# A change to a kernel

A Trainium2 kernel in raw Bass. Each change is traced through the code before it is run; then its result is given, and at the end why.

## The inputs

The reference program's inputs, by name, type and shape:

~~~text
L0_attn_x: float32 [4, 512, 128]
L0_attn_Wqa: float32 [128, 64]
L0_attn_Wqb: float32 [64, 128]
L0_attn_Wkva: float32 [128, 32]
L0_attn_Wkvb: float32 [32, 64]
L0_attn_Wout: float32 [128, 128]
L0_attn_bout: float32 [128]
L0_ffn_wi: float32 [512, 128]
L0_ffn_bi: float32 [512]
L0_ffn_wo: float32 [128, 512]
L0_ffn_bo: float32 [128]
L0_ffn_lora_A: float32 [8, 16, 128]
L0_ffn_lora_B: float32 [8, 512, 16]
L0_ffn_gate_w: float32 [8, 128]
L0_ffn_gate_b: float32 [8]
~~~

## The kernel

This version passes the check below. Parts that the changes do not touch are left out, as marked.

~~~python
from contextlib import ExitStack
import concourse.bass as bass
from concourse import mybir
ALU = mybir.AluOpType
ACT = mybir.ActivationFunctionType
AX = mybir.AxisListType
F32 = mybir.dt.float32
BF16 = mybir.dt.bfloat16
P = 128
LN_EPS = 1e-5
MASKED = -1e30
SLOTS = 8
MAX_ROW = 48
NPOS = 11
MAX_UNITS = 11
EXP_UNITS = 10
MAX_LEAD = 6
FIRST_AT = [(2, 2), (2, 7), (2, 9), (3, 0)]
RELU_AT = [(2, 3), (2, 8), (2, 10), (3, 0)]
SECOND_AT = [(2, 6), (2, 10), (3, 1), (3, 3)]
HIDDEN_AT = [(2, 7), (3, 0), (3, 2), (3, 4)]
DOWN_AT = [(3, 5), (3, 6), (3, 7), (3, 8)]
SETUP_IDENT = 3
SETUP = 9
def max_at(n, g, p):
    if p < MAX_UNITS - MAX_LEAD:
        return n + 1, (g + 1) % 4, p + MAX_LEAD
    return n + 2, (g + 2) % 4, p - (MAX_UNITS - MAX_LEAD)
def max_place(k):
    if k == 0:
        return 0, 0, 4, P
    if k < 3:
        return 1, 2 * (k - 1), 2, 2 * P
    if k < 7:
        return 2, k - 3, 1, 3 * P
    return 3, k - 7, 1, 4 * P
def exp_place(k):
    if k < 4:
        return [(k, 0, 0)]
    if k < 8:
        return [(k - 4, 1, 0), (k - 4, 3, 3 * P)]
    return [(2 * (k - 8), 2, 0), (2 * (k - 8) + 1, 2, 2 * P)]
def bass_preln_attention_moe_lora(nc: bass.Bass, x, w_q, w_kv, w_big, rows, tables, y):
    B, _, T, E = x.shape
    S = T * P
    D = 8
    H = E // D
    G = 4
    HG = H // G
    HK = H + G
    QL = w_q.shape[0]
    KVL = w_kv.shape[0]
    NE = 8
    R = P // NE
    FC = 4
    QKV = (HK + G) * D
    SCALE = float(D) ** -0.5
    assert S == 512 and E == P and HG == 4 and T == 4
    with ExitStack() as ctx:
        def sb(name, shape, dt=F32):
            return ctx.enter_context(nc.sbuf_tensor(name, shape, dt))
        def sem(name):
            return ctx.enter_context(nc.semaphore(name))
# ... lines 64 to 83 left out
        ident_f = sb("ident_f", [P, P])
# ... lines 85 to 116 left out
        att_t = sb("att_t", [P, S])
        x1 = sb("x1", [P, T, E])
# ... lines 119 to 123 left out
        xn2_t = sb("xn2_t", [P, S])
        logit = sb("logit", [P, T, NE])
# ... lines 126 to 132 left out
        gate = sb("gate", [P, T])
        tie = sb("tie", [P, T, NE])
        tmax = sb("tmax", [P, T])
        hot1 = sb("hot1", [P, T, NE])
        hot2 = sb("hot2", [P, T, NE])
        hot_d = sb("hot_d", [P, T, NE])
        u1 = sb("u1", [P, T, NE, R])
        ud = sb("ud", [P, T, NE, R])
        u1_t = sb("u1_t", [P, S])
        ud_t = sb("ud_t", [P, S])
        relu1 = sb("relu1", [P, FC, S])
        hid = sb("hid", [P, FC, S])
        ffn = sb("ffn", [P, T, E])
        gated = sb("gated", [P, T, E])
        y_sb = sb("y_sb", [P, T, E])
        max_ps = ctx.enter_context(nc.psum_tensor("max_ps", [P, 2, S], F32))
        sc_ps = ctx.enter_context(nc.psum_tensor("sc_ps", [P, 2, S], F32))
        pv_ps = ctx.enter_context(nc.psum_tensor("pv_ps", [P, S], F32))
        a_ps = ctx.enter_context(nc.psum_tensor("a_ps", [P, S], F32))
        f_ps = ctx.enter_context(nc.psum_tensor("f_ps", [P, 2, S], F32))
# ... lines 153 to 166 left out
        const_done = sem("const_done")
        a_full = sem("a_full")
        f_full = [sem("f_full0"), sem("f_full1")]
        passed = sem("passed")
        x1_done = sem("x1_done")
        logit_read = sem("logit_read")
        max_full = sem("max_full")
        max_done = sem("max_done")
        sc_full = sem("sc_full")
        exp_done = sem("exp_done")
        masked = sem("masked")
        pv_full = sem("pv_full")
        o_copied = sem("o_copied")
# ... lines 180 to 202 left out
        u_done = sem("u_done")
        ut_done = sem("ut_done")
        relu_done = sem("relu_done")
        hid_done = sem("hid_done")
        ffn_done = sem("ffn_done")
# ... lines 208 to 218 left out
        HEAD_START = [(stats2, 1), (hid_done, FC), (ffn_done, 1), (y_done, 1), (y_out, 16)]
        block = ctx.enter_context(nc.Block())
        def a_jobs(first, last):
            jobs = []
            for g in range(G):
                if not (last and g >= 2):
                    jobs += [("q_t", g), ("k_t", g)]
                if g > 0 and not (last and g == 3):
                    jobs.append(("max_t", g))
                if not (first and g == 0):
                    jobs.append(("out_t", g))
                if g == 0:
                    jobs.append(("max_t", g))
            return jobs
        PRO_JOBS = [("q_t", 0), ("k_t", 0), ("q_t", 1), ("k_t", 1), ("max_t", 0)]
        def a_index(b, name, g=0):
            if isinstance(b, int) and b < 0:
                return PRO_JOBS.index((name, g))
            if isinstance(b, int) and b == B:
                return (len(PRO_JOBS) + len(a_jobs(True, False)) + (B - 2) * len(a_jobs(False, False))
                        + len(a_jobs(False, True)))
            first, last = isinstance(b, int) and b == 0, isinstance(b, int) and b == B - 1
            k = a_jobs(first, last).index((name, g))
            if first:
                return len(PRO_JOBS) + k
            return (b - 1) * len(a_jobs(False, False)) + (len(PRO_JOBS) + len(a_jobs(True, False)) + k)
        def a_previous(b, name, g=0):
            if isinstance(b, int) and b < 0:
                k = PRO_JOBS.index((name, g))
                if k == 0:
                    return qt_done, 0
                return a_reader(*PRO_JOBS[k - 1])
            if isinstance(b, int) and b == B:
                return a_reader("out_t", 4 * B - 2)
            jobs = a_jobs(isinstance(b, int) and b == 0, isinstance(b, int) and b == B - 1)
            k = jobs.index((name, g))
            if k == 0:
                return a_reader("out_t", 4 * b - 2) if not isinstance(b, int) or b else a_reader("max_t", 0)
            before, at = jobs[k - 1]
            return a_reader(before, 4 * b + at + {"q_t": 2, "k_t": 2, "out_t": -1, "max_t": 1}[before])
        def a_reader(name, group):
            return {"q_t": qt_done, "k_t": kt_done, "out_t": att_done, "max_t": maxt_done}[name], group + 1
        F_PREP = [["xn1_t", "qkv1"], ["qkv0"]]
        F_FFN = [["x1", "xn2_t", "logit", "u1_t", "c0", "c0+", "c2", "c2+"],
                 ["att_t", "u", "ud_t", "c1", "c1+", "c3", "c3+", "ffn"]]
        def f_bank(name):
            return 0 if name in F_PREP[0] + F_FFN[0] else 1
        def f_use(b, name):
            bank = f_bank(name)
            if name in F_PREP[bank]:
                ffns = 0 if isinstance(b, int) and b < 2 else b - 2
                preps, k = b, F_PREP[bank].index(name)
            else:
                ffns, k = b, F_FFN[bank].index(name)
                preps = min(b + 3, B) if isinstance(b, int) else b + 3
            return bank, len(F_FFN[bank]) * ffns + (len(F_PREP[bank]) * preps + k)
# ... lines 275 to 291 left out
        def f_reader(b, name):
            if name[0] == "c":
                if name[-1] == "+":
                    return hid_done, FC * (b + 1) + int(name[1]) + 1
                return relu_done, FC * b + int(name[1]) + 1
            return {"xn1_t": (xn1t_done, b + 1), "qkv0": (raw_done, 2 * b + 1), "qkv1": (raw_done, 2 * b + 2),
                    "att_t": (att_t_done, b + 1), "x1": (x1_done, b + 1), "xn2_t": (xn2t_done, b + 1),
                    "u": (u_done, 2 * b + 2), "logit": (logit_read, b + 1), "u1_t": (ut_done, 2 * b + 1),
                    "ud_t": (ut_done, 2 * b + 2), "ffn": (ffn_done, b + 2)}[name]
        def wait_from(eng, semaphore, value):
            if not (isinstance(value, int) and value <= 0):
                eng.wait_ge(semaphore, value)
        def wait_apart(eng, semaphore, value):
            eng.wait_ge(semaphore, value)
            if not isinstance(value, int):
                eng.sem_inc(passed, 1)
        def rotation(t0, t1):
            both = raw[:, t0:t1, 0:HK * D].rearrange("p t (h d) -> p t h d", d=D)
            a, b, cos, sin = (v[:, t0:t1] for v in (rot_a, rot_b, cos_t, sin_t))
            n, h = t1 - t0, D // 2
            return [(a, both, cos.to_broadcast([P, n, HK, D])),
                    (b[:, :, :, 0:h], both[:, :, :, h:D], sin[:, :, :, 0:h].to_broadcast([P, n, HK, h])),
                    (b[:, :, :, h:D], both[:, :, :, 0:h], sin[:, :, :, h:D].to_broadcast([P, n, HK, h]))]
        def rotation_sums(t0, t1):
            return [(rq[:, t0 * H:t1 * H, :].rearrange("p (t h) d -> p t h d", h=H),
                     rot_a[:, t0:t1, 0:H, :], rot_b[:, t0:t1, 0:H, :]),
                    (rk[:, t0 * G:t1 * G, :].rearrange("p (t h) d -> p t h d", h=G),
                     rot_a[:, t0:t1, H:HK, :], rot_b[:, t0:t1, H:HK, :])]
        @block.sync
        def _(sp):
# ... lines 322 to 325 left out
            sp.dma_start(wbig[:, :], w_big).then_inc(big_in, 16)
            sp.dma_start(row_sb[:, :], rows.to_broadcast([P, 2 * E + NE])).then_inc(big_in, 16)
            def load_x(b):
                wait_from(sp, xn1_done, b)
                sp.dma_start(x_sb[:, :, :], x[b]).then_inc(x_in, 16)
            def load_residual(b):
                wait_from(sp, bias_added, b)
                sp.dma_start(x_res[:, :, :], x[b]).then_inc(xres_in, 16)
            def max_rows(n, g):
                sp.wait_ge(maxt_done, n + 1)
                for c in range(2):
                    r = 64 * c + MAX_ROW
                    sp.dma_start(q_t[r:r + 3, g, :, :], max_t[3 * c:3 * c + 3, :, :]).then_inc(max_rows_in, 16)
            def store(b):
                sp.wait_ge(y_done, b + 2)
                sp.dma_start(y[b], y_sb[:, :, :]).then_inc(y_out, 16)
            def step(b, first=False, last=False, load=True):
                for g in range(G):
                    if g == 1:
                        load_residual(b)
                        if load:
                            load_x(b + 2)
                    if not (last and g == 3):
                        max_rows(4 * b + g + 1, (g + 1) % G)
                    if g == 3 and not first:
                        store(b - 1)
# ... lines 352 to 365 left out
            def done(ins):
                nonlocal n_setup
                ins.then_inc(setup, 1)
                n_setup += 1
# ... lines 370 to 386 left out
            def rstd(stats, n, var, ve, out, chain, k, ready):
                wait_apart(pool, stats, n)
                nc.gpsimd.tensor_scalar(ve[:, :], var[:, :, 1], LN_EPS, None, ALU.add).then_inc(chain, 1)
                pool.wait_ge(chain, k)
                nc.gpsimd.tensor_tensor(out[:, :], ve[:, :], neg_half[:, :], ALU.pow).then_inc(ready, 1)
            def rstd1_of(b):
                rstd(stats1, b + 1, mv1, ve1, rstd1, c_pool, 2 * b if not isinstance(b, int) or b else 1, rstd1_done)
            def rotate_products(b):
                pool.wait_ge(raw_done, 2 * b + 2)
                for out, in0, in1 in rotation(0, T):
                    last = nc.gpsimd.tensor_tensor(out, in0, in1, ALU.mult)
                last.then_inc(c_pool, 1)
            def rotate_sums(b):
                pool.wait_ge(c_pool, 2 * b + 1)
                pool.wait_ge(parts_done, 2 * b)
                for out, in0, in1 in rotation_sums(0, T):
                    last = nc.gpsimd.tensor_tensor(out, in0, in1, ALU.add)
                last.then_inc(rope_done, 1)
            def split_rests(b):
                pool.wait_ge(high_done, 2 * b + 1)
                nc.gpsimd.tensor_tensor(rest_q[:, :, :], rq[:, :, :], q_slots[:, :, 0, :], ALU.subtract)\
                  .then_inc(rest_done, 1)
                pool.wait_ge(high_done, 2 * b + 2)
                nc.gpsimd.tensor_tensor(rest_k[:, :, :], rk[:, :, :], k_slots[:, :, 0, 2, :], ALU.subtract)\
                  .then_inc(rest_done, 1)
            def values(b, g0, g1):
                wait_from(pool, pv_full, 4 * b + g1 - 4)
                wait_apart(pool, raw_done, 2 * b + 2)
                v = raw[:, :, HK * D:QKV].rearrange("p t (g d) -> p t g d", d=D)
                nc.gpsimd.tensor_copy(v_aug[:, :, g0:g1, 0:D], v[:, :, g0:g1, :]).then_inc(v_done, 1)
# ... lines 417 to 427 left out
            def add_out_bias(b):
                pool.wait_ge(xres_in, 16 * (b + 1))
                pool.wait_ge(big_in, 32)
                pool.wait_ge(stats2, b + 1)
                nc.gpsimd.tensor_tensor(x_bias[:, :, :], x_res[:, :, :],
                                        bout_row.rearrange("p (o d) -> p o d", o=1).to_broadcast([P, T, E]),
                                        ALU.add).then_inc(bias_added, 1)
            def rstd2_of(b):
                rstd(stats2, b + 2, mv2, ve2, rstd2, c_pool2, b + 1, rstd2_done)
            def step(b, first=False, last=False):
                for g in range(G):
                    n = 4 * b + g
                    if g == 0 and not last:
                        rstd1_of(b + 1)
                    if g == 1 and not first:
                        rstd2_of(b - 1)
                    if g == 1 and not last:
                        rotate_sums(b + 1)
                    clear_later_keys(n, g, 0)
                    if g == 0 and not first:
                        values(b, 3, 4)
                        add_out_bias(b - 1)
                    if g == 1 and not last:
                        split_rests(b + 1)
                    clear_later_keys(n, g, 1)
                    clear_later_keys(n, g, 2)
                    if g == 0 and not last:
                        rotate_products(b + 1)
                    clear_later_keys(n, g, 3)
                    if g == 3 and not last:
                        values(b + 1, 0, 3)
# ... lines 459 to 470 left out
        def _(act):
            def a_read(b, name, g=0):
                act.wait_ge(a_full, a_index(b, name, g) + 1)
            def raw_copy(b, j):
                bank, k = f_use(b, f"qkv{j}")
                act.wait_ge(f_full[bank], k + 1)
                if j == 0:
                    wait_from(act, rope_done, b)
                    wait_from(act, v_done, 2 * b)
                nc.scalar.activation(raw[:, 2 * j:2 * j + 2, :],
                                     f_ps[:, bank, 0:2 * QKV].rearrange("p (t c) -> p t c", t=2), ACT.Copy)\
                  .then_inc(raw_done, 1)
            def k_t_copy(n, step, slot, g):
                a_read(step, "k_t", slot)
                wait_from(act, sc_full, EXP_UNITS * (n - 3))
                nc.scalar.activation(k_t[0:64, g, 0, :], a_bf[0:64, 0:S], ACT.Copy)
                nc.scalar.activation(k_t[64:P, g, 1, :], a_bf[64:P, 0:S], ACT.Copy).then_inc(kt_done, 1)
            def max_t_copy(n, step, slot):
                a_read(step, "max_t", slot)
                wait_from(act, max_rows_in, 32 * n)
                nc.scalar.activation(max_t[:, :, :], a_bf[0:6, :].rearrange("p (a q) -> p a q", a=2), ACT.Copy)\
                  .then_inc(maxt_done, 1)
            def exp_unit(n, g, k):
                if k == 0:
                    wait_from(act, pv_full, n - 1)
                act.wait_ge(sc_full, EXP_UNITS * n + k + 1)
                nc.scalar.activation(probs[:, g % 2, k, :], sc_ps[:, k % 2, :], ACT.Exp, scale=SCALE)\
                  .then_inc(exp_done, 1)
            def o_copy(n):
                act.wait_ge(pv_full, n + 1)
                wait_from(act, att_done, n)
                nc.scalar.activation(o_sb[:, :], pv_ps[:, :], ACT.Copy).then_inc(o_copied, 1)
            def f_copy(b, name, out, ready):
                bank, k = f_use(b, name)
                act.wait_ge(f_full[bank], k + 1)
                nc.scalar.activation(out[:, :], f_ps[:, bank, :], ACT.Copy).then_inc(ready, 1)
            def router_exp(b):
                act.wait_ge(logit_done, b + 1)
                nc.scalar.activation(ex[:, :, :], logit[:, :, :], ACT.Exp).then_inc(ex_done, 1)
            def relu(b, c):
                bank, k = f_use(b, f"c{c}")
                act.wait_ge(f_full[bank], k + 1)
                act.wait_ge(hid_done, FC * (b + 1))
                nc.scalar.activation(relu1[:, c, :], f_ps[:, bank, :], ACT.Relu, bias=bi[:, c:c + 1])\
                  .then_inc(relu_done, 1)
            def ffn_task(b, g, p):
                if (g, p) == (1, 4):
                    f_copy(b, "xn2_t", xn2_t, xn2t_done)
                if (g, p) == (1, 7):
                    router_exp(b)
                if (g, p) == (2, 1):
                    f_copy(b, "u1_t", u1_t, ut_done)
                if (g, p) == (2, 5):
                    f_copy(b, "ud_t", ud_t, ut_done)
                if (g, p) in RELU_AT:
                    relu(b, RELU_AT.index((g, p)))
            def step(b, first=False, last=False):
                for g in range(G):
                    n = 4 * b + g
                    for p in range(NPOS):
                        if p == (7 if g or first else 8) and not (last and g == 3):
                            max_t_copy(n + 1, b, g)
                        if p < EXP_UNITS:
                            exp_unit(n, g, p)
                        if p == 2 and not (last and g >= 2):
                            k_t_copy(n + 2, b, g, (g + 2) % G)
                        if g == 0 and p == 5 and not last:
                            f_copy(b + 1, "xn1_t", xn1_t, xn1t_done)
                        if p == 4 and not (first and g == 0):
                            o_copy(n - 1)
                        if g == 0 and not last:
                            if p == 7:
                                raw_copy(b + 1, 0)
                            if p == 8:
                                raw_copy(b + 1, 1)
                        if not first:
                            ffn_task(b - 1, g, p)
            act.wait_ge(wqkv_ps, 1)
            nc.scalar.activation(wqkv[:, :], max_ps[:, 0, 0:QKV], ACT.Copy).then_inc(wqkv_done, 1)
            f_copy(0, "xn1_t", xn1_t, xn1t_done)
            raw_copy(0, 0)
# ... lines 552 to 566 left out
        def _(dve):
            def norm_stats(xs, st, mv, chain, k, ready):
                for t in range(T):
                    last = nc.vector.bn_stats(st[:, t, :], xs[:, t, :])
                last.then_inc(chain, 1)
                wait_apart(dve, chain, k)
                for t in range(T):
                    last = nc.vector.bn_aggr(mv[:, t, :], st[:, t, :])
                last.then_inc(ready, 1)
            def normalise(xs, mv, rs, out, tiles, ready):
                for t in tiles:
                    last = nc.vector.tensor_scalar(out[:, t, :], xs[:, t, :], mv[:, t, 0:1], rs[:, t:t + 1],
                                                   ALU.subtract, ALU.mult)
                if t == T - 1:
                    last.then_inc(ready, 1)
            def stats1_of(b):
                dve.wait_ge(x_in, 16 * (b + 1))
                norm_stats(x_sb, st1, mv1, c_prep, b + 1, stats1)
            def normalise1(b, half):
                dve.wait_ge(rstd1_done, b + 1)
                wait_from(dve, xn1t_done, b)
                normalise(x_sb, mv1, rstd1, xn1, range(2 * half, 2 * half + 2), xn1_done)
# ... lines 589 to 599 left out
            def high_q(b):
                dve.wait_ge(rope_done, b + 1)
                wait_from(dve, qt_done, 4 * b)
                nc.vector.tensor_copy(q_slots[:, :, 0:3, :], rq[:, :, :].rearrange("p r (o d) -> p r o d", o=1)
                                      .to_broadcast([P, T * H, 3, D])).then_inc(high_done, 1)
            def high_k(b):
                wait_from(dve, kt_done, 4 * b)
                for e in range(2):
                    last = nc.vector.tensor_copy(k_slots[:, :, e, 2:5, :], rk[:, :, :].rearrange("p r (o d) -> p r o d", o=1)
                                                 .to_broadcast([P, T * G, 3, D]))
                last.then_inc(high_done, 1)
            def rests_first():
                dve.wait_ge(high_done, 1)
                nc.vector.tensor_tensor(rest_q[:, :, :], rq[:, :, :], q_slots[:, :, 0, :], ALU.subtract).then_inc(rest_done, 1)
                dve.wait_ge(high_done, 2)
                nc.vector.tensor_tensor(rest_k[:, :, :], rk[:, :, :], k_slots[:, :, 0, 2, :], ALU.subtract).then_inc(rest_done, 1)
            def mid_q(b):
                dve.wait_ge(rest_done, 2 * b + 1)
                nc.vector.tensor_copy(q_slots[:, :, 3:6:2, :], rest_q[:, :, :].rearrange("p r (o d) -> p r o d", o=1)
                                      .to_broadcast([P, T * H, 2, D])).then_inc(mid_done, 1)
            def mid_k(b):
                dve.wait_ge(rest_done, 2 * b + 2)
                for e in range(2):
                    last = nc.vector.tensor_copy(k_slots[:, :, e, 0:6:5, :], rest_k[:, :, :].rearrange("p r (o d) -> p r o d", o=1)
                                                 .to_broadcast([P, T * G, 2, D]))
                last.then_inc(mid_done, 1)
            def low_q(b):
                dve.wait_ge(mid_done, 2 * b + 1)
                nc.vector.tensor_tensor(q_slots[:, :, 4, :], rest_q[:, :, :], q_slots[:, :, 3, :], ALU.subtract)\
                  .then_inc(parts_done, 1)
            def low_k(b):
                dve.wait_ge(mid_done, 2 * b + 2)
                for e in range(2):
                    last = nc.vector.tensor_tensor(k_slots[:, :, e, 1, :], rest_k[:, :, :], k_slots[:, :, e, 0, :], ALU.subtract)
                last.then_inc(parts_done, 1)
            def q_t_copy(n, step, slot, g):
                dve.wait_ge(a_full, a_index(step, "q_t", slot) + 1)
                wait_from(dve, sc_full, EXP_UNITS * (n - 3))
                nc.vector.tensor_copy(q_t[:, g, :, :].rearrange("p a q -> p (a q)"), a_bf[:, :])\
                  .then_inc(qt_done, 1)
            def max_unit(n, g, k):
                t, h0, nh, width = max_place(k)
                dve.wait_ge(max_full, MAX_UNITS * n + k + 1)
                if k == 0:
                    wait_from(dve, max_parts_done, n)
                src = max_ps[:, (g + k) % 2, 0:nh * width].rearrange("p (h k) -> p h k", h=nh)
                nc.vector.tensor_reduce(neg_max[:, t, h0:h0 + nh], src, AX.X, ALU.max, negate=True)\
                  .then_inc(max_done, 1)
# ... lines 648 to 669 left out
            def att_t_copy(b):
                bank, k = f_use(b, "att_t")
                dve.wait_ge(f_full[bank], k + 1)
                nc.vector.tensor_copy(att_t[:, :], f_ps[:, bank, :]).then_inc(att_t_done, 1)
            def residual(b):
                bank, k = f_use(b, "x1")
                dve.wait_ge(f_full[bank], k + 1)
                dve.wait_ge(bias_added, b + 1)
                dve.wait_ge(y_done, b + 1)
                nc.vector.tensor_tensor(x1[:, :, :], f_ps[:, bank, :].rearrange("p (t d) -> p t d", t=T),
                                        x_bias[:, :, :], ALU.add).then_inc(x1_done, 1)
            def stats2_of(b):
                dve.wait_ge(x1_done, b + 1)
                norm_stats(x1, st2, mv2, c_ffn, (ROUTER_CHAIN + 1) * b + 1, stats2)
            def normalise2(b, half):
                dve.wait_ge(rstd2_done, b + 1)
                normalise(x1, mv2, rstd2, xn2, range(2 * half, 2 * half + 2), xn2_done)
            def over(a):
                return a[:, :].rearrange("p (t o) -> p t o", o=1).to_broadcast([P, T, NE])
            ROUTER_CHAIN = 13
            def linked(b, i):
                dve.wait_ge(c_ffn, (ROUTER_CHAIN + 1) * b + (i + 1))
            def link(ins):
                ins.then_inc(c_ffn, 1)
            rank = rank_row.rearrange("p (o e) -> p o e", o=1).to_broadcast([P, T, NE])
            def router_logits(b):
                bank, k = f_use(b, "logit")
                dve.wait_ge(f_full[bank], k + 1)
                nc.vector.tensor_tensor(logit[:, :, :], f_ps[:, bank, 0:T * NE].rearrange("p (t e) -> p t e", t=T),
                                        gate_b_row.rearrange("p (o e) -> p o e", o=1).to_broadcast([P, T, NE]),
                                        ALU.add).then_inc(logit_read, 1)
                dve.wait_ge(logit_read, b + 1)
                link(nc.vector.tensor_reduce(lmax[:, :], logit[:, :, :], AX.X, ALU.max))
                linked(b, 1)
                nc.vector.tensor_tensor(logit[:, :, :], logit[:, :, :], over(lmax), ALU.subtract)\
                  .then_inc(logit_done, 1)
            def router_best(b):
                dve.wait_ge(ex_done, b + 1)
                link(nc.vector.tensor_reduce(top1[:, :], ex[:, :, :], AX.X, ALU.max))
                nc.vector.tensor_reduce(esum[:, :], ex[:, :, :], AX.X, ALU.add)
                linked(b, 2)
                link(nc.vector.tensor_tensor(tie[:, :, :], ex[:, :, :], over(top1), ALU.is_equal))
            def router_ties(b, i):
                linked(b, i)
                link(nc.vector.tensor_tensor(tie[:, :, :], tie[:, :, :], rank, ALU.mult))
                linked(b, i + 1)
                link(nc.vector.tensor_reduce(tmax[:, :], tie[:, :, :], AX.X, ALU.max))
            def router_first(b):
                linked(b, 5)
                link(nc.vector.tensor_tensor(hot1[:, :, :], tie[:, :, :], over(tmax), ALU.is_equal))
                nc.vector.reciprocal(ersum[:, :], esum[:, :])
            def router_others(b):
                linked(b, 6)
                link(nc.vector.scalar_tensor_tensor(out=ex[:, :, :], in0=hot1[:, :, :], scalar=-2.0,
                                                    in1=ex[:, :, :], op0=ALU.mult, op1=ALU.add))
                linked(b, 7)
                link(nc.vector.tensor_reduce(top2[:, :], ex[:, :, :], AX.X, ALU.max))
            def router_next(b):
                linked(b, 8)
                link(nc.vector.tensor_tensor(tie[:, :, :], ex[:, :, :], over(top2), ALU.is_equal))
                link(nc.vector.tensor_tensor(tsum[:, :], top1[:, :], top2[:, :], ALU.add))
            def router_second(b):
                linked(b, 12)
                link(nc.vector.tensor_tensor(hot2[:, :, :], tie[:, :, :], over(tmax), ALU.is_equal))
                nc.vector.tensor_tensor(gate[:, :], tsum[:, :], ersum[:, :], ALU.mult)
                linked(b, 13)
                nc.vector.tensor_tensor(hot_d[:, :, :], hot2[:, :, :], hot1[:, :, :], ALU.subtract).then_inc(hot_done, 1)
            def low_rank(b, expert):
                bank, k = f_use(b, "u")
                dve.wait_ge(f_full[bank], k + 1)
                if expert == 0:
                    linked(b, 6)
                else:
                    dve.wait_ge(hot_done, b + 1)
                out, hot = ((u1, hot1), (ud, hot_d))[expert]
                nc.vector.tensor_tensor(out[:, :, :, :], f_ps[:, bank, :].rearrange("p (t e r) -> p t e r", t=T, e=NE),
                                        hot[:, :, :].rearrange("p t (e o) -> p t e o", o=1)
                                        .to_broadcast([P, T, NE, R]), ALU.mult).then_inc(u_done, 1)
            def hidden(b, c):
                bank, k = f_use(b, f"c{c}+")
                dve.wait_ge(f_full[bank], k + 1)
                nc.vector.scalar_tensor_tensor(out=hid[:, c, :], in0=f_ps[:, bank, :], scalar=neg_bi[:, c:c + 1],
                                               in1=relu1[:, c, :], op0=ALU.max, op1=ALU.add).then_inc(hid_done, 1)
            def add_out_const(b):
                bank, k = f_use(b, "ffn")
                dve.wait_ge(f_full[bank], k + 1)
                nc.vector.tensor_tensor(ffn[:, :, :], f_ps[:, bank, :].rearrange("p (t d) -> p t d", t=T),
                                        out_const[:, :].rearrange("p (o d) -> p o d", o=1).to_broadcast([P, T, E]),
                                        ALU.add).then_inc(ffn_done, 1)
            def output(b):
                dve.wait_ge(ffn_done, b + 2)
                dve.wait_ge(y_out, 16 * (b + 1))
                for t in range(T):
                    last = nc.vector.scalar_tensor_tensor(out=y_sb[:, t, :], in0=ffn[:, t, :], scalar=gate[:, t:t + 1],
                                                          in1=x1[:, t, :], op0=ALU.mult, op1=ALU.add)
                last.then_inc(y_done, 1)
            def ffn_task(b, g, p):
                if (g, p) == (0, 8):
                    att_t_copy(b)
                if (g, p) == (0, 10):
                    residual(b)
                if (g, p) == (1, 0):
                    stats2_of(b)
                if (g, p) == (1, 2):
                    normalise2(b, 0)
                if (g, p) == (1, 3):
                    normalise2(b, 1)
                if (g, p) in ROUTER_AT:
                    task, *args = ROUTER_AT[g, p]
                    task(b, *args)
                if (g, p) in HIDDEN_AT:
                    hidden(b, HIDDEN_AT.index((g, p)))
                if (g, p) == (3, 8):
                    add_out_const(b)
                if (g, p) == (3, 9):
                    output(b)
            def step(b, first=False, last=False):
                for g in range(G):
                    n = 4 * b + g
                    for p in range(NPOS):
                        if p == 5 and not (last and g == 3):
                            split_max(n + 1)
                        if (g, p) == (0, 0) and not last:
                            stats1_of(b + 1)
                        m, place, k = max_at(n, g, p)
                        if not (last and (g == 3 or g == 2 and k < MAX_LEAD)):
                            max_unit(m, place, k)
                        if p == 0 and not (last and g >= 2):
                            q_t_copy(n + 2, b, g, (g + 2) % G)
                        if p == (9 if g else 5) and not (first and g == 0):
                            normalise_att(n - 1, b if g else b - 1, b, g, (g - 1) % G)
                        if not last and (g, p) in PREP_AT:
                            task, *args = PREP_AT[g, p]
                            task(b + 1, *args)
                        if not first:
                            ffn_task(b - 1, g, p)
            ROUTER_AT = {(1, 6): [router_logits], (1, 7): [router_best], (1, 8): [router_ties, 3], (1, 9): [router_first],
                         (1, 10): [low_rank, 0], (2, 0): [router_others], (2, 1): [router_next],
                         (2, 2): [router_ties, 10], (2, 3): [router_second], (2, 4): [low_rank, 1]}
            PREP_AT = {(0, 2): [normalise1, 0], (0, 3): [normalise1, 1], (1, 3): [high_q],
                       (1, 4): [high_k], (1, 7): [mid_q], (1, 8): [mid_k], (1, 9): [low_q], (1, 10): [low_k]}
            stats1_of(0)
            nc.vector.memset(q_parts[:, :, MAX_ROW:], 0.0)
            nc.vector.memset(k_parts[:, :, :, MAX_ROW:MAX_ROW + 3], 1.0)
            nc.vector.memset(k_parts[:, :, :, MAX_ROW + 3:], 0.0)
            normalise1(0, 0)
            normalise1(0, 1)
# ... lines 817 to 847 left out
        def _(pe):
            def a_write(step, name, g=0):
                wait_from(pe, *a_previous(step, name, g))
            def f_write(b, name):
                for semaphore, value in f_previous(b, name):
                    pe.wait_ge(semaphore, value)
                return f_bank(name)
            def project(b, j):
                bank = f_write(b, f"qkv{j}")
                pe.wait_ge(xn1t_done, b + 1)
                for i in range(2):
                    t = 2 * j + i
                    last = nc.tensor.matmul(f_ps[:, bank, i * QKV:(i + 1) * QKV], xn1_t[:, t * P:(t + 1) * P], wqkv[:, :],
                                            start=True, stop=True)
                last.then_inc(f_full[bank], 1)
            def xn1_transpose(b):
                f_transpose(b, "xn1_t", lambda t: xn1[:, t, :], xn1_done, b + 1)
# ... lines 865 to 873 left out
            def k_transpose(b, step, slot, g):
                a_write(step, "k_t", slot)
                pe.wait_ge(parts_done, 2 * b + 2)
                for t in range(T):
                    last = nc.tensor.transpose(a_bf[:, t * P:(t + 1) * P],
                                               k_parts[:, t * G + g, :, :].rearrange("p e r -> p (e r)"), ident_b[:, :])
                last.then_inc(a_full, 1)
# ... lines 881 to 893 left out
            def max_transpose(n, step, slot):
                a_write(step, "max_t", slot)
                pe.wait_ge(max_parts_done, n + 1)
                for pp in range(2):
                    for t in range(T):
                        last = nc.tensor.transpose(a_bf[0:6, pp * S + t * P:pp * S + (t + 1) * P],
                                                   max_parts[:, t, 2 * pp:2 * pp + 2, :].rearrange("p h c -> p (h c)"),
                                                   ident_b[:, :])
                last.then_inc(a_full, 1)
            def exp_unit(n, g, k):
                if k == 0:
                    pe.wait_ge(max_rows_in, 32 * (n + 1))
                wait_from(pe, exp_done, EXP_UNITS * n + k - 1)
                for h, j, col in exp_place(k):
                    last = nc.tensor.matmul(sc_ps[:, k % 2, col:col + S - j * P], k_t[:, g, h % 2, j * P:(j + 1) * P],
                                            q_t[:, g, h // 2, j * P:S], start=True, stop=True)
                last.then_inc(sc_full, 1)
            def weigh_values(n, b, g, k):
                j = (0, 1, 3, 2)[k]
                if k == 0:
                    wait_from(pe, o_copied, n)
                    pe.wait_ge(v_done, 2 * b + (2 if g == G - 1 else 1))
                pe.wait_ge(masked, 4 * n + k + 1)
                for h in range(HG):
                    unit, col = next((u, c) for u in range(EXP_UNITS) for hh, jj, c in exp_place(u) if (hh, jj) == (h, j))
# ... lines 919 to 923 left out
            def out_transpose(n, step, slot):
                a_write(step, "out_t", slot)
                pe.wait_ge(o_copied, n + 1)
                for t in range(T):
                    last = nc.tensor.transpose(a_ps[:, t * P:(t + 1) * P], o_sb[:, t * P:(t + 1) * P], ident_f[:, :])
                last.then_inc(a_full, 1)
            def f_transpose(b, name, src, ready, value):
                bank = f_write(b, name)
                pe.wait_ge(ready, value)
                for t in range(T):
                    last = nc.tensor.transpose(f_ps[:, bank, t * P:(t + 1) * P], src(t), ident_f[:, :])
                last.then_inc(f_full[bank], 1)
            def token_major(b, name, lhs, rhs, width, ready, value):
                bank = f_write(b, name)
                pe.wait_ge(ready, value)
                for t in range(T):
                    last = nc.tensor.matmul(f_ps[:, bank, t * width:(t + 1) * width], lhs[:, t * P:(t + 1) * P], rhs,
                                            start=True, stop=True)
                last.then_inc(f_full[bank], 1)
            def first_expert(b, c):
                bank = f_write(b, f"c{c}")
                nc.tensor.matmul(f_ps[:, bank, :], wi_t[:, c, :], xn2_t[:, :], start=True, stop=False, skip_group_check=True)
                pe.wait_ge(ut_done, 2 * b + 1)
                nc.tensor.matmul(f_ps[:, bank, :], lb_t[:, c, :], u1_t[:, :], start=False, stop=False,
                                 skip_group_check=True).then_inc(f_full[bank], 1)
            def second_expert(b, c):
                bank = f_write(b, f"c{c}+")
                pe.wait_ge(ut_done, 2 * b + 2)
                nc.tensor.matmul(f_ps[:, bank, :], lb_t[:, c, :], ud_t[:, :], start=False, stop=True,
                                 skip_group_check=True).then_inc(f_full[bank], 1)
            def down(b, t):
                if t == 0:
                    f_write(b, "ffn")
                    pe.wait_ge(hid_done, FC * (b + 2))
                bank, _ = f_use(b, "ffn")
                for c in range(FC):
                    last = nc.tensor.matmul(f_ps[:, bank, t * P:(t + 1) * P], hid[:, c, t * P:(t + 1) * P],
                                            wo_t[:, c, :], start=c == 0, stop=c == FC - 1)
                if t == T - 1:
                    last.then_inc(f_full[bank], 1)
            def ffn_task(b, g, p):
                if (g, p) == (0, 8):
                    f_transpose(b, "att_t", lambda t: att[:, t, :, :].rearrange("p h d -> p (h d)"), att_done, 4 * (b + 1))
                if (g, p) == (0, 9):
                    token_major(b, "x1", att_t, wout, P, att_t_done, b + 1)
                if (g, p) == (1, 4):
                    f_transpose(b, "xn2_t", lambda t: xn2[:, t, :], xn2_done, b + 1)
                if (g, p) == (1, 5):
                    token_major(b, "logit", xn2_t, gate_t, NE, xn2t_done, b + 1)
                    token_major(b, "u", xn2_t, la_t, P, xn2t_done, b + 1)
                if (g, p) == (2, 0):
                    f_transpose(b, "u1_t", lambda t: u1[:, t, :, :].rearrange("p e r -> p (e r)"), u_done, 2 * b + 1)
                if (g, p) == (2, 5):
                    f_transpose(b, "ud_t", lambda t: ud[:, t, :, :].rearrange("p e r -> p (e r)"), u_done, 2 * b + 2)
                if (g, p) in FIRST_AT:
                    first_expert(b, FIRST_AT.index((g, p)))
                if (g, p) in SECOND_AT:
                    second_expert(b, SECOND_AT.index((g, p)))
                if (g, p) in DOWN_AT:
                    down(b, DOWN_AT.index((g, p)))
            def step(b, first=False, last=False):
                for g in range(G):
                    n = 4 * b + g
                    for p in range(NPOS):
                        if p == (9 if g else 5) and not (first and g == 0):
                            out_transpose(n - 1, b, g)
                        m, place, k = max_at(n, g, p)
                        if not (last and (g == 3 or g == 2 and k < MAX_LEAD)):
                            max_unit(m, place, k)
                        if p < EXP_UNITS:
                            exp_unit(n, g, p)
                        if p < T and not (first and g == 0):
                            weigh_values(n - 1, b if g else b - 1, (g - 1) % G, p)
                        if not (last and g >= 2):
                            if p == 0:
                                q_transpose(b + (g >= 2), b, g, (g + 2) % G)
                            if p == 1:
                                k_transpose(b + (g >= 2), b, g, (g + 2) % G)
                        if p == (6 if g or first else 7) and not (last and g == 3):
                            max_transpose(n + 1, b, g)
                        if g == 0 and not last:
                            if p == 4:
                                xn1_transpose(b + 1)
                            if p == 6:
                                project(b + 1, 0)
                            if p == 7:
                                project(b + 1, 1)
                        if not first:
                            ffn_task(b - 1, g, p)
            pe.wait_ge(small_in, 32)
            nc.tensor.matmul(max_ps[:, 0, 0:P], wq_in[:, 0:P], wq_in[:, P:2 * P], start=True, stop=True)
            nc.tensor.matmul(max_ps[:, 0, P:QKV], wkv_in[:, 0:P], wkv_in[:, P:P + QKV - P], start=True, stop=True)\
              .then_inc(wqkv_ps, 1)
            pe.wait_ge(setup, SETUP_IDENT)
            xn1_transpose(0)
            pe.wait_ge(wqkv_done, 1)
            project(0, 0)
            project(0, 1)
            pe.wait_ge(big_in, 32)
            for c in range(FC):
                last = nc.tensor.matmul(max_ps[:, 1, 0:E], bi[:, c:c + 1].to_broadcast([P, P]), wo_t[:, c, :],
                                        start=c == 0, stop=c == FC - 1)
            last.then_inc(const_ps, 1)
            pe.wait_ge(setup, SETUP)
            pe.wait_ge(cleared, 1)
            q_transpose(0, -1, 0, 0)
# ... lines 1030 to 1051 left out
def kernel(**inputs):
# ... lines 1053 to 1057 left out
    B, S, E = x.shape
    T = S // P
    G, D = 4, 8
    H = E // D
    NE, R, _ = w["L0_ffn_lora_A"].shape
    F = w["L0_ffn_wi"].shape[0]
    FC = F // P
# ... lines 1065 to 1072 left out
    def by_token(a):
        return a.reshape(T, P, D).transpose(1, 0, 2).reshape(P, T * D)
    rank = np.tile(np.arange(NE, 0, -1, dtype=np.float32), (P, 1))
# ... lines 1076 to 1093 left out
    args = [nc.dram_tensor(k, v.shape, mybir.dt.from_np(v.dtype), kind="ExternalInput").ap() for k, v in arrays.items()]
    y = nc.dram_tensor("y", (B, P, T, E), F32, kind="ExternalOutput").ap()
# ... lines 1096 to 1099 left out
~~~

## The check

Each version is built for the chip and then run in the instruction-level simulator with its race detector on. The run must end, and the outputs must be finite and agree with the reference within bounds. A version can fail by a data race, a semaphore race, a deadlock, NaN or inf, wrong values, a read of memory that it has not written, or a refusal by the build. The simulator fills memory that was never written with NaN and refuses most reads of bytes that still belong to an earlier tile.

## Change 1, to the kernel above

~~~diff
--- before.py
+++ after.py
@@ -15,11 +15,12 @@
 MAX_UNITS = 11
 EXP_UNITS = 10
 MAX_LEAD = 6
-FIRST_AT = [(2, 2), (2, 7), (2, 9), (3, 0)]
-RELU_AT = [(2, 3), (2, 8), (2, 10), (3, 0)]
-SECOND_AT = [(2, 6), (2, 10), (3, 1), (3, 3)]
-HIDDEN_AT = [(2, 7), (3, 0), (3, 2), (3, 4)]
-DOWN_AT = [(3, 5), (3, 6), (3, 7), (3, 8)]
+BASE_AT = [(1, 8), (1, 9), (2, 9), (2, 10)]
+FIRST_AT = [(2, 4), (2, 5), (2, 9), (2, 10)]
+RELU_AT = [(2, 5), (2, 6), (2, 10), (3, 0)]
+SECOND_AT = [(2, 7), (2, 7), (3, 0), (3, 1)]
+HIDDEN_AT = [(2, 8), (2, 9), (3, 1), (3, 2)]
+DOWN_AT = [(3, 3), (3, 4), (3, 5), (3, 6)]
 SETUP_IDENT = 3
 SETUP = 9
 def max_at(n, g, p):
@@ -136,6 +137,7 @@
         hot1 = sb("hot1", [P, T, NE])
         hot2 = sb("hot2", [P, T, NE])
         hot_d = sb("hot_d", [P, T, NE])
+        u = sb("u", [P, S])
         u1 = sb("u1", [P, T, NE, R])
         ud = sb("ud", [P, T, NE, R])
         u1_t = sb("u1_t", [P, S])
@@ -170,6 +172,7 @@
         passed = sem("passed")
         x1_done = sem("x1_done")
         logit_read = sem("logit_read")
+        u_copied = sem("u_copied")
         max_full = sem("max_full")
         max_done = sem("max_done")
         sc_full = sem("sc_full")
@@ -223,6 +226,8 @@
             for g in range(G):
                 if not (last and g >= 2):
                     jobs += [("q_t", g), ("k_t", g)]
+                if g == 2 and not first:
+                    jobs += [("u1_t", 0), ("ud_t", 0)]
                 if g > 0 and not (last and g == 3):
                     jobs.append(("max_t", g))
                 if not (first and g == 0):
@@ -231,12 +236,12 @@
                     jobs.append(("max_t", g))
             return jobs
         PRO_JOBS = [("q_t", 0), ("k_t", 0), ("q_t", 1), ("k_t", 1), ("max_t", 0)]
+        LAST_JOBS = [("out_t", 0), ("u1_t", 0), ("ud_t", 0)]
         def a_index(b, name, g=0):
             if isinstance(b, int) and b < 0:
                 return PRO_JOBS.index((name, g))
             if isinstance(b, int) and b == B:
-                return (len(PRO_JOBS) + len(a_jobs(True, False)) + (B - 2) * len(a_jobs(False, False))
-                        + len(a_jobs(False, True)))
+                return a_index(B - 1, "out_t", 3) + 1 + LAST_JOBS.index((name, g))
             first, last = isinstance(b, int) and b == 0, isinstance(b, int) and b == B - 1
             k = a_jobs(first, last).index((name, g))
             if first:
@@ -249,18 +254,21 @@
                     return qt_done, 0
                 return a_reader(*PRO_JOBS[k - 1])
             if isinstance(b, int) and b == B:
-                return a_reader("out_t", 4 * B - 2)
+                k = LAST_JOBS.index((name, g))
+                return [a_reader("out_t", 4 * B - 2), a_reader("out_t", 4 * B - 1), (ut_done, 2 * B - 1)][k]
             jobs = a_jobs(isinstance(b, int) and b == 0, isinstance(b, int) and b == B - 1)
             k = jobs.index((name, g))
             if k == 0:
                 return a_reader("out_t", 4 * b - 2) if not isinstance(b, int) or b else a_reader("max_t", 0)
             before, at = jobs[k - 1]
+            if before in ("u1_t", "ud_t"):
+                return ut_done, 2 * b - 1 if before == "u1_t" else 2 * b
             return a_reader(before, 4 * b + at + {"q_t": 2, "k_t": 2, "out_t": -1, "max_t": 1}[before])
         def a_reader(name, group):
             return {"q_t": qt_done, "k_t": kt_done, "out_t": att_done, "max_t": maxt_done}[name], group + 1
         F_PREP = [["xn1_t", "qkv1"], ["qkv0"]]
-        F_FFN = [["x1", "xn2_t", "logit", "u1_t", "c0", "c0+", "c2", "c2+"],
-                 ["att_t", "u", "ud_t", "c1", "c1+", "c3", "c3+", "ffn"]]
+        F_FFN = [["x1", "xn2_t", "logit", "c0", "c0+", "c2", "c2+"],
+                 ["att_t", "u", "c1", "c1+", "c3", "c3+", "ffn"]]
         def f_bank(name):
             return 0 if name in F_PREP[0] + F_FFN[0] else 1
         def f_use(b, name):
@@ -296,8 +304,7 @@
                 return relu_done, FC * b + int(name[1]) + 1
             return {"xn1_t": (xn1t_done, b + 1), "qkv0": (raw_done, 2 * b + 1), "qkv1": (raw_done, 2 * b + 2),
                     "att_t": (att_t_done, b + 1), "x1": (x1_done, b + 1), "xn2_t": (xn2t_done, b + 1),
-                    "u": (u_done, 2 * b + 2), "logit": (logit_read, b + 1), "u1_t": (ut_done, 2 * b + 1),
-                    "ud_t": (ut_done, 2 * b + 2), "ffn": (ffn_done, b + 2)}[name]
+                    "u": (u_copied, b + 1), "logit": (logit_read, b + 1), "ffn": (ffn_done, b + 2)}[name]
         def wait_from(eng, semaphore, value):
             if not (isinstance(value, int) and value <= 0):
                 eng.wait_ge(semaphore, value)
@@ -504,6 +511,9 @@
                 bank, k = f_use(b, name)
                 act.wait_ge(f_full[bank], k + 1)
                 nc.scalar.activation(out[:, :], f_ps[:, bank, :], ACT.Copy).then_inc(ready, 1)
+            def a_copy(b, name, out):
+                a_read(b + 1, name)
+                nc.scalar.activation(out[:, :], a_ps[:, :], ACT.Copy).then_inc(ut_done, 1)
             def router_exp(b):
                 act.wait_ge(logit_done, b + 1)
                 nc.scalar.activation(ex[:, :, :], logit[:, :, :], ACT.Exp).then_inc(ex_done, 1)
@@ -518,10 +528,12 @@
                     f_copy(b, "xn2_t", xn2_t, xn2t_done)
                 if (g, p) == (1, 7):
                     router_exp(b)
-                if (g, p) == (2, 1):
-                    f_copy(b, "u1_t", u1_t, ut_done)
+                if (g, p) == (1, 6):
+                    f_copy(b, "u", u, u_copied)
+                if (g, p) == (2, 3):
+                    a_copy(b, "u1_t", u1_t)
                 if (g, p) == (2, 5):
-                    f_copy(b, "ud_t", ud_t, ut_done)
+                    a_copy(b, "ud_t", ud_t)
                 if (g, p) in RELU_AT:
                     relu(b, RELU_AT.index((g, p)))
             def step(b, first=False, last=False):
@@ -530,10 +542,10 @@
                     for p in range(NPOS):
                         if p == (7 if g or first else 8) and not (last and g == 3):
                             max_t_copy(n + 1, b, g)
+                        if p == 2 and not (last and g >= 2):
+                            k_t_copy(n + 2, b, g, (g + 2) % G)
                         if p < EXP_UNITS:
                             exp_unit(n, g, p)
-                        if p == 2 and not (last and g >= 2):
-                            k_t_copy(n + 2, b, g, (g + 2) % G)
                         if g == 0 and p == 5 and not last:
                             f_copy(b + 1, "xn1_t", xn1_t, xn1t_done)
                         if p == 4 and not (first and g == 0):
@@ -735,14 +747,13 @@
                 linked(b, 13)
                 nc.vector.tensor_tensor(hot_d[:, :, :], hot2[:, :, :], hot1[:, :, :], ALU.subtract).then_inc(hot_done, 1)
             def low_rank(b, expert):
-                bank, k = f_use(b, "u")
-                dve.wait_ge(f_full[bank], k + 1)
+                dve.wait_ge(u_copied, b + 1)
                 if expert == 0:
                     linked(b, 6)
                 else:
                     dve.wait_ge(hot_done, b + 1)
                 out, hot = ((u1, hot1), (ud, hot_d))[expert]
-                nc.vector.tensor_tensor(out[:, :, :, :], f_ps[:, bank, :].rearrange("p (t e r) -> p t e r", t=T, e=NE),
+                nc.vector.tensor_tensor(out[:, :, :, :], u[:, :].rearrange("p (t e r) -> p t e r", t=T, e=NE),
                                         hot[:, :, :].rearrange("p t (e o) -> p t e o", o=1)
                                         .to_broadcast([P, T, NE, R]), ALU.mult).then_inc(u_done, 1)
             def hidden(b, c):
@@ -803,11 +814,11 @@
                             task(b + 1, *args)
                         if not first:
                             ffn_task(b - 1, g, p)
-            ROUTER_AT = {(1, 6): [router_logits], (1, 7): [router_best], (1, 8): [router_ties, 3], (1, 9): [router_first],
-                         (1, 10): [low_rank, 0], (2, 0): [router_others], (2, 1): [router_next],
-                         (2, 2): [router_ties, 10], (2, 3): [router_second], (2, 4): [low_rank, 1]}
-            PREP_AT = {(0, 2): [normalise1, 0], (0, 3): [normalise1, 1], (1, 3): [high_q],
-                       (1, 4): [high_k], (1, 7): [mid_q], (1, 8): [mid_k], (1, 9): [low_q], (1, 10): [low_k]}
+            ROUTER_AT = {(1, 7): [router_logits], (1, 8): [router_best], (1, 9): [router_ties, 3], (1, 10): [router_first],
+                         (2, 0): [low_rank, 0], (2, 1): [router_others], (2, 2): [router_next],
+                         (2, 3): [router_ties, 10], (2, 4): [router_second], (2, 5): [low_rank, 1]}
+            PREP_AT = {(0, 2): [normalise1, 0], (0, 3): [normalise1, 1], (1, 4): [high_q], (1, 6): [high_k],
+                       (1, 7): [mid_q], (1, 8): [mid_k], (1, 9): [low_q], (1, 10): [low_k]}
             stats1_of(0)
             nc.vector.memset(q_parts[:, :, MAX_ROW:], 0.0)
             nc.vector.memset(k_parts[:, :, :, MAX_ROW:MAX_ROW + 3], 1.0)
@@ -940,9 +951,18 @@
                     last = nc.tensor.matmul(f_ps[:, bank, t * width:(t + 1) * width], lhs[:, t * P:(t + 1) * P], rhs,
                                             start=True, stop=True)
                 last.then_inc(f_full[bank], 1)
-            def first_expert(b, c):
+            def u_transpose(b, name, src, ready):
+                a_write(b + 1, name)
+                pe.wait_ge(u_done, ready)
+                for t in range(T):
+                    last = nc.tensor.transpose(a_ps[:, t * P:(t + 1) * P],
+                                               src[:, t, :, :].rearrange("p e r -> p (e r)"), ident_f[:, :])
+                last.then_inc(a_full, 1)
+            def base(b, c):
                 bank = f_write(b, f"c{c}")
                 nc.tensor.matmul(f_ps[:, bank, :], wi_t[:, c, :], xn2_t[:, :], start=True, stop=False, skip_group_check=True)
+            def first_expert(b, c):
+                bank = f_bank(f"c{c}")
                 pe.wait_ge(ut_done, 2 * b + 1)
                 nc.tensor.matmul(f_ps[:, bank, :], lb_t[:, c, :], u1_t[:, :], start=False, stop=False,
                                  skip_group_check=True).then_inc(f_full[bank], 1)
@@ -971,14 +991,17 @@
                 if (g, p) == (1, 5):
                     token_major(b, "logit", xn2_t, gate_t, NE, xn2t_done, b + 1)
                     token_major(b, "u", xn2_t, la_t, P, xn2t_done, b + 1)
-                if (g, p) == (2, 0):
-                    f_transpose(b, "u1_t", lambda t: u1[:, t, :, :].rearrange("p e r -> p (e r)"), u_done, 2 * b + 1)
+                if (g, p) == (2, 2):
+                    u_transpose(b, "u1_t", u1, 2 * b + 1)
                 if (g, p) == (2, 5):
-                    f_transpose(b, "ud_t", lambda t: ud[:, t, :, :].rearrange("p e r -> p (e r)"), u_done, 2 * b + 2)
-                if (g, p) in FIRST_AT:
-                    first_expert(b, FIRST_AT.index((g, p)))
-                if (g, p) in SECOND_AT:
-                    second_expert(b, SECOND_AT.index((g, p)))
+                    u_transpose(b, "ud_t", ud, 2 * b + 2)
+                for c in range(FC):
+                    if (g, p) == BASE_AT[c]:
+                        base(b, c)
+                    if (g, p) == FIRST_AT[c]:
+                        first_expert(b, c)
+                    if (g, p) == SECOND_AT[c]:
+                        second_expert(b, c)
                 if (g, p) in DOWN_AT:
                     down(b, DOWN_AT.index((g, p)))
             def step(b, first=False, last=False):
~~~

### Trace

1. The diff, hunk by hunk.
- Tables: `BASE_AT` is new; `FIRST_AT`, `RELU_AT`, `SECOND_AT`, `HIDDEN_AT`, `DOWN_AT` move.
- New SBUF tensor `u` [128, 512] fp32 and new semaphore `u_copied`.
- `a_jobs` gains `u1_t`, `ud_t` in g == 2 when not first; `LAST_JOBS`, `a_index` and `a_previous` follow.
- `F_FFN` loses `u1_t` (bank 0) and `ud_t` (bank 1); the reader of `u` becomes `(u_copied, b + 1)`.
- ACT: `a_copy` reads `a_ps`; tasks at (1,6), (2,3), (2,5); `k_t_copy` moves before `exp_unit` at p == 2.
- DVE: `low_rank` reads SBUF `u`; router tasks run one place later, `high_q` and `high_k` move.
- PE: `u_transpose` into `a_ps`; `base` is split from `first_expert`; a loop over c issues the three kinds.

2. Does `a_jobs` match the PE issue order? Middle step, g == 2: list q_t, k_t, u1_t, ud_t, max_t, out_t. PE issues q at p=0, k at 1, `u_transpose` u1 at 2, ud at 5, max at 6, out at 9. Equal. Last step, g == 2: u1_t, ud_t, max_t, out_t; q and k are skipped by `not (last and g >= 2)`. Equal. First step has neither and calls no `ffn_task`.

3. Index values. PRO has 5 jobs, the first step 15, a middle step 18. Middle b=1: `u1_t` has k = 4 + 4 + 2 = 10, index 5+15+10 = 30, so ACT waits `a_full` >= 31. At b = B the base is the index of `("out_t", 3)` plus one, and that is the final job of the last step. Then out_t, u1_t, ud_t are +0, +1, +2. `a_copy(b)` uses `a_read(b + 1, name)` and `u_transpose(b)` uses `a_write(b + 1, name)`, with b the FFN batch, so both name the same step.

4. Reuse of the `a_ps` bank. For u1_t in a middle step the predecessor is k_t slot 2: `kt_done` >= 4b+5, which is group n+2 = 4b+4. In the last step the predecessor is out_t slot 1: `att_done` >= 4b+1, group 4b. For ud_t: `ut_done` >= 2b-1 with b the step, that is 2(b-1)+1. For max_t: `ut_done` >= 2b. The conditional expression binds only to the second tuple element, so a pair is returned. Tail: `att_done` 4B-1, `att_done` 4B, `ut_done` 2B-1; all three name the right reader.

5. F banks. Increments on `f_full[0]` per FFN: x1, xn2_t, logit, c0, c0+, c2, c2+ = 7, the list length. Bank 1: att_t, u, c1, c1+, c3, c3+, ffn = 7. `base` increments nothing and `first_expert` increments once, so "c" still counts one. PE order in bank 0: (0,9), (1,4), (1,5), base (1,8), first (2,4), second (2,7), base and first (2,9), second (3,0). Bank 1: (0,8), (1,5), base (1,9), first (2,5), second (2,7), base and first (2,10), second (3,1), down from (3,3). Both follow the lists. The body of `f_previous` is left out and not guessed at.

6. Can a foreign group break the accumulation left open from (1,8) to (2,4)? Prep writes `xn1_t`, `qkv0`, `qkv1` occur only at g == 0. Between base c0 and second c0 nothing else writes bank 0, and between base c1 and second c1 nothing else writes bank 1. The Trainium skill's PSUM page says `first_mm` clears only the bank it targets; the transposes at (2,2) and (2,5) go to `a_ps`, a different tensor of one full bank. The partial sums survive.

7. `first_expert` lost its `f_write`. What wait went with it? The one on the bank's former reader, now taken in `base` earlier on the same queue. Base c0 follows the reader of logit (`logit_read`), c1 the reader of u (`u_copied`), c2 hidden 0, c3 hidden 1. `base` reads `xn2_t` with no own wait, but `token_major(b, "logit", ...)` already waited `xn2t_done` >= b+1 on PE.

8. SBUF `u`, read after write: both `low_rank` calls wait `u_copied` >= b+1. Write after read: can ACT overwrite `u` for b+1 while DVE still reads it in `low_rank(b, 1)`? That read completes with `u_done` = 2b+2; PE waits for it in `u_transpose(b, "ud_t")`, later issues the u matmuls of b+1 and increments `f_full[1]`, on which ACT's `f_copy` waits. Ordered, since matmuls complete in program order.

9. Other overwrites. `u1` and `ud` for b+1: DVE waits `u_copied` b+2, which follows ACT's wait on `f_full[1]`, which follows PE's transposes of b. `u1_t` and `ud_t`: ACT waits `a_full` of the new transpose, after the old experts' matmuls at (2,10) and (3,1). `xn2_t`: its last read is base c3 at (2,10), and its next write waits on a later PE transpose. `hid`: hidden(b+1) waits a PE increment later than down(b). `relu1`: `hid_done` >= FC*(b+1) kept.

10. Progress around g = 1. DVE (1,7) router_logits needs PE (1,5). ACT (1,6) `f_copy` u needs PE (1,5), ACT (1,7) router_exp needs DVE (1,7), and DVE (1,8) needs ACT (1,7). PE base (1,8) needs DVE (1,7), whose `max_unit` needs PE (1,7). `high_q` at (1,4) needs `rope_done`, issued by Pool before clearing in g = 1; `mid_q` (1,7) needs Pool's split_rests, which waits `high_done` from (1,4) and (1,6). `clear_later_keys` is left out; its slot 0 precedes split_rests as before.

11. Progress in g = 2. PE k_transpose (2,1) needs `parts_done` from DVE (1,10) and `qt_done` from DVE (2,0). ACT `k_t_copy` now precedes exp unit 2: it needs only PE (2,1), and PE exp_unit 1 needs exp unit 0. No cycle. PE (2,2) needs that copy and DVE (2,0) low_rank. ACT (2,3) needs PE (2,2). PE (2,4) needs ACT (2,3). PE (2,5) ud needs DVE (2,5) low_rank 1, whose `max_unit` PE issued earlier at (2,5). ACT (2,5) needs that ud transpose. PE exp_unit 6 needs exp units up to 4, all before ACT's `a_copy`; max_transpose (2,6) needs ACT (2,5). Closed. `split_max` is left out; its place is unchanged.

12. The tail of the FFN. PE (2,7) needs relu 0 and 1, ACT (2,5) and (2,6); both firsts were issued by (2,5). DVE hidden (2,8), (2,9) need PE (2,7). PE (2,9) needs hidden 0 from (2,8). PE (2,10) needs hidden 1 from DVE (2,9), whose normalise_att needs PE's out_transpose at the start of (2,9). Relu c2 (2,10) precedes PE (3,0); relu c3 at ACT (3,0) needs PE (2,10), and PE (3,1) needs it. Hidden at (3,1), (3,2) precedes down at (3,3), which waits `hid_done` FC*(b+2).

13. Router chain: the link order is unchanged, with low_rank 0 still after router_first, so `linked(b, 6)` keeps meaning hot1. `hot1` and `ex` keep their order on DVE.

14. Operands: ACT reads fp32 PSUM into fp32 SBUF, and DVE reads two SBUF inputs both starting at partition 0. `u` adds 2 KiB per partition; the total cannot be formed from the printed lines, and growth is small.

15. Forecast. Nothing printed opens a race, miscount or cycle. The riskiest new access is ACT's overwrite of `u` against DVE's second read, closed by `pe.wait_ge(u_done, ready)` before PE's later `f_full[1]` increment. What remains is in unseen lines: `f_previous` and the epilogue's calls. A pass is expected.

Verdict before the run: it passes the check (chance of passing: 86 in 100).

### Result

The version passed the check.

## Why change 1 passed

A near version deadlocked:

~~~text
DeadlockException: Deadlock detected!
simulate(): machine quiescent with 7 timeline(s) still parked — deadlock:
  Core 0: ACT waits for PE, PE waits for ACT.
  The program has branches, so an instruction said to be still to come may never run.
  Core 0: ACT is stuck at I-764 (Activation, kernel.py:504): sc_full (Sem121) is 62 and must be >= 63. PE I-2800 (Matmult, kernel.py:919) adds 1 on each pass of its loop, and PE is stuck in that loop at I-3280; 79 more instructions would add to it.
[cut]
~~~

From that version to this one:

~~~diff
--- before.py
+++ after.py
@@ -17,6 +17,6 @@
 MAX_LEAD = 6
 BASE_AT = [(1, 8), (1, 9), (2, 9), (2, 10)]
-FIRST_AT = [(2, 3), (2, 4), (2, 9), (2, 10)]
-RELU_AT = [(2, 4), (2, 5), (2, 10), (3, 0)]
+FIRST_AT = [(2, 4), (2, 5), (2, 9), (2, 10)]
+RELU_AT = [(2, 5), (2, 6), (2, 10), (3, 0)]
 SECOND_AT = [(2, 7), (2, 7), (3, 0), (3, 1)]
 HIDDEN_AT = [(2, 8), (2, 9), (3, 1), (3, 2)]
@@ -531,5 +531,5 @@
                 if (g, p) == (1, 6):
                     f_copy(b, "u", u, u_copied)
-                if (g, p) == (2, 2):
+                if (g, p) == (2, 3):
                     a_copy(b, "u1_t", u1_t)
                 if (g, p) == (2, 5):
@@ -543,8 +543,8 @@
                         if p == (7 if g or first else 8) and not (last and g == 3):
                             max_t_copy(n + 1, b, g)
+                        if p == 2 and not (last and g >= 2):
+                            k_t_copy(n + 2, b, g, (g + 2) % G)
                         if p < EXP_UNITS:
                             exp_unit(n, g, p)
-                        if p == 2 and not (last and g >= 2):
-                            k_t_copy(n + 2, b, g, (g + 2) % G)
                         if g == 0 and p == 5 and not last:
                             f_copy(b + 1, "xn1_t", xn1_t, xn1t_done)
@@ -992,5 +992,5 @@
                     token_major(b, "logit", xn2_t, gate_t, NE, xn2t_done, b + 1)
                     token_major(b, "u", xn2_t, la_t, P, xn2t_done, b + 1)
-                if (g, p) == (2, 1):
+                if (g, p) == (2, 2):
                     u_transpose(b, "u1_t", u1, 2 * b + 1)
                 if (g, p) == (2, 5):
~~~

The step most easily broken is the new `a_ps` job `u1_t`. Its `a_write` makes PE wait for the reader of the job before it. In a middle step that is `k_t` slot 2, so PE waits until `kt_done` reaches 4b+5, an increment that only ACT's `k_t_copy` makes.

In the near version PE met this wait at (2,1), before it issued `exp_unit` 2 at (2,2). ACT ran `exp_unit` 2 ahead of `k_t_copy` at p == 2. ACT therefore waited for scores that PE had not issued, while PE waited for the copy behind them. The message fits: `sc_full` stood at 62 and ACT needed 63 = 10·6 + 2 + 1, which is unit 2 of group 6, in step 1 at g = 2. PE's stuck wait I-3280 is likely the `kt_done` wait; the message does not name its semaphore.

Here `if p == 2 and not (last and g >= 2): k_t_copy` stands before `exp_unit`, and `if (g, p) == (2, 2): u_transpose` comes after PE's unit 2. By the code, either line alone opens this cycle (not run). The deciding rule is that each engine meets its waits in program order. It follows from the code and the message.

On a chip. No chip run of this version is shown, and a pass in the simulator leaves that open.

The trace in hindsight. The forecast was right, and step 11 decided it: it follows the copy ahead of unit 2 and finds no cycle. One side claim there is false: "PE exp_unit 1 needs exp unit 0". The wait is `EXP_UNITS * n + k - 1` = 10n, met by the previous group's units; unit 2 is the first to need unit 0. The conclusion stands. Step 11 does not show how tight the order was, nor that moving the transpose to (2,2) also opens the cycle. The pass settles, for the checker, the doubts over the left-out `f_previous`, `clear_later_keys`, `split_max` and the epilogue, on which steps 5, 7, 10, 11 and 15 leaned. The recounts of 31, 4b+5, 2B-1 and seven increments per bank hold.

To carry over. When a job is added to a shared PSUM bank, find the engine that drains the job before it, and check that this drain does not sit behind a wait for work that PE issues only after the new job.
